# Tensor-engine idle products rolled into short loops with a wider moving operand, plus line wrapping in the routing code

A Trainium2 kernel in raw Bass, reviewed for correctness before it was run.

## The reference

~~~python
import numpy as np
import jax
import jax.numpy as jnp
def _softmax(x, axis=-1):
    return jax.nn.softmax(x, axis=axis)
def _gelu(x):
    return jax.nn.gelu(x, approximate=True)
def _silu(x):
    return jax.nn.silu(x)
def _sigmoid(x):
    return jax.nn.sigmoid(x)
def _layernorm(x, axis=-1, eps=1e-05):
    m = jnp.mean(x, axis=axis, keepdims=True)
    v = jnp.var(x, axis=axis, keepdims=True)
    return (x - m) / jnp.sqrt(v + eps)
def _scatter_add(tgt, idx, src, axis=0):
    return tgt.at[idx].add(src)
def _segment_sum(src, seg, n):
    return jax.ops.segment_sum(src, seg, n)
kernel_name = 'mk_prb_d1_jaxref_r8_fab4a4'
def setup_inputs(seed: int=0):
    np.random.seed(seed)
    _w = jnp.asarray
    def _L0_attn_setup():
        import jax, jax.numpy as jnp
        import numpy as np
        EPS = 1e-08
        GROUPS = 128
        def log_g(x):
            return jnp.where(x >= 0, jnp.log(jax.nn.relu(x) + 0.5 + EPS), -jax.nn.softplus(-x) + EPS)
        def grouped_linear(x, W):
            B, S, D = x.shape
            G = W.shape[0]
            xg = x.reshape(B, S, G, D // G)
            y = jnp.einsum('bsgi,goi->bsgo', xg, W)
            return y.reshape(B, S, -1)
        def parallel_scan_log(log_coeffs, log_values):
            a_star = jnp.cumsum(log_coeffs + EPS, axis=1)
            log_h0_plus_b_star = jax.lax.cumlogsumexp(log_values - a_star, axis=1)
            return jnp.exp(a_star + log_h0_plus_b_star)
        key = jax.random.key(seed)
        k_x, k_f, k_i, k_h = jax.random.split(key, 4)
        B, S, D, H = (4, 1024, 128, 128)
        din_g, dout_g = (D // GROUPS, H // GROUPS)
        fan_in = din_g
        bound = 1.0 / np.sqrt(fan_in)
        x_t = jax.random.normal(k_x, (B, S, D), dtype=jnp.float32)
        Wf = jax.random.uniform(k_f, (GROUPS, dout_g, din_g), jnp.float32, -bound, bound)
        Wi = jax.random.uniform(k_i, (GROUPS, dout_g, din_g), jnp.float32, -bound, bound)
        Wh = jax.random.uniform(k_h, (GROUPS, dout_g, din_g), jnp.float32, -bound, bound)
        return {'x_t': x_t, 'Wf': Wf, 'Wi': Wi, 'Wh': Wh}
    _L0_attn_in = _L0_attn_setup()
    def _L0_ffn_setup():
        import jax, jax.numpy as jnp
        import numpy as np
        TOP_K = 2
        key = jax.random.key(seed)
        ks = jax.random.split(key, 5)
        B, T, D, F, E = (4, 256, 128, 512, 8)
        s = 0.02
        return {'x': jax.random.normal(ks[0], (B, T, D), jnp.float32), 'gate_w': jax.random.normal(ks[1], (D, E), jnp.float32) * s, 'w1': jax.random.normal(ks[2], (E, D, F), jnp.float32) * s, 'w3': jax.random.normal(ks[3], (E, D, F), jnp.float32) * s, 'w2': jax.random.normal(ks[4], (E, F, D), jnp.float32) * s}
    _L0_ffn_in = _L0_ffn_setup()
    _d = {'L0_attn_x_t': _L0_attn_in['x_t'], 'L0_attn_Wf': _L0_attn_in['Wf'], 'L0_attn_Wi': _L0_attn_in['Wi'], 'L0_attn_Wh': _L0_attn_in['Wh'], 'L0_ffn_gate_w': _L0_ffn_in['gate_w'], 'L0_ffn_w1': _L0_ffn_in['w1'], 'L0_ffn_w3': _L0_ffn_in['w3'], 'L0_ffn_w2': _L0_ffn_in['w2']}
    _x0 = _d['L0_attn_x_t']
    _d['L0_attn_x_t'] = jax.random.normal(jax.random.fold_in(jax.random.key(seed), 1), (8, 256, 128), dtype=_x0.dtype)
    del _x0
    return _d
def reference(L0_attn_x_t, L0_attn_Wf, L0_attn_Wi, L0_attn_Wh, L0_ffn_gate_w, L0_ffn_w1, L0_ffn_w3, L0_ffn_w2):
    def _L0_attn_ref(x_t, Wf, Wi, Wh):
        import jax, jax.numpy as jnp
        import numpy as np
        EPS = 1e-08
        GROUPS = 128
        def log_g(x):
            return jnp.where(x >= 0, jnp.log(jax.nn.relu(x) + 0.5 + EPS), -jax.nn.softplus(-x) + EPS)
        def grouped_linear(x, W):
            B, S, D = x.shape
            G = W.shape[0]
            xg = x.reshape(B, S, G, D // G)
            y = jnp.einsum('bsgi,goi->bsgo', xg, W)
            return y.reshape(B, S, -1)
        def parallel_scan_log(log_coeffs, log_values):
            a_star = jnp.cumsum(log_coeffs + EPS, axis=1)
            log_h0_plus_b_star = jax.lax.cumlogsumexp(log_values - a_star, axis=1)
            return jnp.exp(a_star + log_h0_plus_b_star)
        f_gate = grouped_linear(x_t, Wf)
        i_gate = grouped_linear(x_t, Wi)
        hidden = grouped_linear(x_t, Wh)
        diff = jax.nn.softplus(-f_gate) - jax.nn.softplus(-i_gate)
        log_f = -jax.nn.softplus(diff)
        log_i = -jax.nn.softplus(-diff)
        log_values = log_i + log_g(hidden)
        h_t = parallel_scan_log(log_f, log_values)
        return h_t
    def _L0_ffn_ref(x, gate_w, w1, w3, w2):
        import jax, jax.numpy as jnp
        import numpy as np
        TOP_K = 2
        logits = jnp.einsum('btd,de->bte', x, gate_w)
        probs = jax.nn.softmax(logits, axis=-1)
        expert_weights, expert_indices = jax.lax.top_k(probs, TOP_K)
        expert_weights = expert_weights / expert_weights.sum(-1, keepdims=True)
        E = w1.shape[0]
        out = jnp.zeros_like(x)
        for i in range(E):
            wi = jnp.where(expert_indices == i, expert_weights, 0.0).sum(-1)
            h = jax.nn.silu(jnp.einsum('btd,df->btf', x, w1[i])) * jnp.einsum('btd,df->btf', x, w3[i])
            out = out + jnp.einsum('btf,fd->btd', h, w2[i]) * wi[..., None]
        return out
    x = L0_attn_x_t
    xn = _layernorm(x, axis=-1)
    x = x + _L0_attn_ref(xn, L0_attn_Wf, L0_attn_Wi, L0_attn_Wh) + _L0_ffn_ref(xn, L0_ffn_gate_w, L0_ffn_w1, L0_ffn_w3, L0_ffn_w2)
    return x
_drawn_inputs = setup_inputs
def setup_inputs(seed=0):
    import zlib
    import numpy as np
    out = dict(_drawn_inputs(seed))
    spreads = {}
    factors = {'L0_ffn_gate_w': 8.0,
     'L0_ffn_w1': 8.0,
     'L0_ffn_w3': 8.0,
     'L0_ffn_w2': 8.0,
     'L0_attn_Wf': 6.197,
     'L0_attn_Wi': 5.353}
    for name, (base, spread) in spreads.items():
        noise = np.random.default_rng([zlib.crc32(name.encode()), seed]).standard_normal(out[name].shape)
        drawn = base * np.exp(spread * noise) if base else spread * noise
        out[name] = jnp.asarray(drawn.astype(out[name].dtype))
    for name, factor in factors.items():
        out[name] = (out[name] * factor).astype(out[name].dtype)
    return out
~~~

## The kernel before

This version passed the check below.

Parts that the change does not touch are left out, as marked.

~~~python
from contextlib import ExitStack
import concourse.bass as bass
from concourse import mybir
ALU = mybir.AluOpType
ACT = mybir.ActivationFunctionType
AX = mybir.AxisListType
F32 = mybir.dt.float32
F16 = mybir.dt.float16
BF16 = mybir.dt.bfloat16
I32 = mybir.dt.int32
F32R = mybir.dt.float32r
P = 128
TOP_K = 2
LN_EPS = 1e-5
EPS = 1e-8
LOOP = 4
GATE_CAP = 40.0
MASKED = -3.0e38
WARM_START = 85
WARM_TURN = 6
WARM_INVERSE = 115
WARM_BLOCKS = 120
def bcast(ap, pattern, offset=0):
    return bass.AP(ap.tensor, ap.offset + offset, [list(ap.ap[0])] + pattern)
def mixed_layer(nc, x, Wf, Wi, Wh, gate_w, w1, w3, w2, out):
    B, S, D = x.shape
    E, _, F = w1.shape
    T = B * S
    NT = T // P
    FC = F // P
    NSET = TOP_K * NT
    NB = T * TOP_K // P + E - 1
    assert D == P and T <= 2 ** 11 and 2 * LOOP < NB and S == 2 * P
    ROW = D + TOP_K
    x_rows = x.rearrange("b (h p) d -> p (b h) d", p=P)
    out_rows = out.rearrange("b (h p) d -> p (b h) d", p=P)
    xn_rows = nc.dram_tensor("xn_rows", [T, ROW], F32).ap()
    y_rows = nc.dram_tensor("y_rows", [(TOP_K * NT + NB) * P, D], F32).ap()
    with ExitStack() as ctx:
        def sb(name, shape, dt=F32):
            return ctx.enter_context(nc.sbuf_tensor(name, shape, dt))
        def sem(name):
            return ctx.enter_context(nc.semaphore(name))
        W1, W3, W2 = 0, 1, 2
        HI, LO = 0, 1
# ... lines 46 to 49 left out
        minus_cols = sb("minus_cols", [P, 3])
        ident = sb("ident", [P, P])
        before = sb("before", [P, P], BF16)
        ones = sb("ones", [P, P], BF16)
        expert_worth = sb("expert_worth", [P, E])
        block_edge = sb("block_edge", [P, NT])
        block_no = sb("block_no", [P, NB])
        count_up = sb("count_up", [P, P])
        row_no = sb("row_no", [P, P, NSET], F16)
        block_no_of = sb("block_no_of", [P, NB, NSET], F16)
        token_no1 = sb("token_no1", [P, NSET], F16)
        dump_row = sb("dump_row", [P, NB])
        keep_going = sb("keep_going", [P, E, NT])
        xs = sb("xs", [P, NT, D])
# ... lines 64 to 73 left out
        best_worth = sb("best_worth", [P, NT])
        is_choice = sb("is_choice", [P, TOP_K, NT, E])
        chosen = sb("chosen", [P, NT, E], BF16)
        top_logit = sb("top_logit", [P, TOP_K, NT])
        picked = sb("picked", [P, TOP_K, NT, E])
        gap = sb("gap", [P, NT])
        gap_exp = sb("gap_exp", [P, NT])
        gap_sum = sb("gap_sum", [P, NT])
        count = sb("count", [P, E])
        over_edge = sb("over_edge", [P, E, NT])
        blocks = sb("blocks", [P, E])
        blocks_end = sb("blocks_end", [P, E])
        first_block = sb("first_block", [P, E])
        run_add = sb("run_add", [P, E, NT])
        tile_base = sb("tile_base", [P, E, NT])
        slot_of = sb("slot_of", [P, NT, E])
        slot = sb("slot", [P, NSET])
        slot_i = sb("slot_i", [P, NSET], I32)
        slot_block_i = sb("slot_block_i", [P, NSET], I32)
        slot_block = sb("slot_block", [P, NSET], F16)
        slot_row_i = sb("slot_row_i", [P, NSET], I32)
        slot_row = sb("slot_row", [P, NSET], F16)
        in_row = sb("in_row", [P, P, NSET], F16)
        in_block = sb("in_block", [P, NB, NSET], F16)
        inv1 = sb("inv1", [P, TOP_K, NB])
        second = sb("second", [P, NB])
        is_first = sb("is_first", [P, NB])
        any1 = sb("any1", [P, NB])
# ... lines 102 to 104 left out
        passed = sb("passed", [1, NB, E])
        expert_f = sb("expert_f", [1, NB])
        expert_at = sb("expert_at", [1, NB], I32)
        xnT = sb("xnT", [P, T])
        f_part = sb("f_part", [P, T])
# ... lines 110 to 121 left out
        yb = sb("yb", [P, LOOP, D])
        y_back_at = [raw[:, k * T:(k + 1) * T].rearrange("p (t d) -> p t d", d=D) for k in range(TOP_K)]
        bank = [ctx.enter_context(nc.psum_tensor(f"bank{n}", [P, 512], F32)) for n in range(8)]
        gate_ps, up_ps, hT_ps = bank[0:2], bank[2:4], bank[4]
        xgT_ps, y_ps, h_ps = bank[5][:, 0:P], bank[6][:, 0:2 * P], bank[7][:, 0:S]
        logits_ps, earlier_ps, total_ps = (bank[n][:, 0:NT * E] for n in (4, 5, 6))
        inverse_ps = bank[7][:, 0:TOP_K * NB]
        x_in = [sem(f"x_in{q}") for q in range(4)]
        cols_in = sem("cols_in")
# ... lines 131 to 148 left out
        counts_ready = sem("counts_ready")
        slot_ready = sem("slot_ready")
        gap_ready = sem("gap_ready")
        gap_exp_ready = sem("gap_exp_ready")
        share_step = sem("share_step")
# ... lines 154 to 157 left out
        index_ready = sem("index_ready")
        expert_ready = sem("expert_ready")
        hi_ready = sem("hi_ready")
        lo_ready = sem("lo_ready")
# ... lines 162 to 191 left out
        QT = NT // 4
        HT = NT // 2
        RAW = 4 * F
        NCONST = 9
# ... lines 196 to 209 left out
        def run_blocks(eng, body, lead):
            for b in range(lead):
                body(None, b)
            with eng.Fori(0, B) as g:
                for c in range(lead, lead + LOOP):
                    body(g, c)
# ... lines 216 to 245 left out
                sp.wait_ge(out_ready, q + 1)
                sp.dma_start(out_rows[:, q * QT:(q + 1) * QT, :], base[:, q * QT:(q + 1) * QT, :]
                             ).then_inc(out_stored, 16)
            sp.wait_ge(out_stored, 64)
        @block.gpsimd
        def _(pool):
            nc.gpsimd.iota(count_up[:, :], [[1, P]], base=0, channel_multiplier=0,
                           allow_small_or_imprecise_dtypes=True).then_inc(count_up_ready, 1)
            nc.gpsimd.memset(ident[:, :], 0.0).then_inc(consts_zero, 1)
            nc.gpsimd.memset(before[:, :], 1.0).then_inc(consts_zero, 1)
            nc.gpsimd.memset(keep_going[:, :, :], 1.0).then_inc(consts_zero, 1)
            nc.gpsimd.memset(ones[:, :], 1.0).then_inc(consts_ready, 1)
            pool.wait_ge(consts_zero, 3)
            nc.gpsimd.affine_select(out=ident[:, :], in_=ident[:, :], compare_op=ALU.not_equal, fill=1.0,
                                    base=0, pattern=[[-1, P]], channel_multiplier=1).then_inc(consts_ready, 1)
            nc.gpsimd.affine_select(out=before[:, :], in_=before[:, :], compare_op=ALU.is_gt, fill=0.0,
                                    base=0, pattern=[[1, P]], channel_multiplier=-1).then_inc(consts_ready, 1)
            nc.gpsimd.memset(keep_going[:, :, 0:1], 0.0).then_inc(consts_ready, 1)
            for tile, pattern, start, per_partition in (
                    (expert_worth[:, :], [[-1, E]], E, 0), (block_edge[:, :], [[P, NT]], 0, 0),
                    (block_no[:, :], [[1, NB]], 0, 0), (token_no1[:, :], [[0, TOP_K], [P, NT]], 1, 1), (dump_row[:, :], [[P, NB]], TOP_K * T + 1, 1)):
                nc.gpsimd.iota(tile, pattern, base=start, channel_multiplier=per_partition,
                               allow_small_or_imprecise_dtypes=True).then_inc(consts_ready, 1)
            pool.wait_ge(cols_in, 64)
            nc.gpsimd.tensor_scalar(minus_cols[:, :], gru_cols[:, :], -1.0, None, ALU.mult).then_inc(minus_ready, 1)
            def low_part(n):
                pool.wait_ge(hi_ready, n + 1)
                at = slice(n * RAW, (n + 1) * RAW)
                nc.gpsimd.tensor_tensor(split[:, LO, at], raw[:, n * RAW:(n + 1) * RAW],
                                        split[:, HI, at].bitcast(F32), ALU.subtract).then_inc(lo_ready, 1)
            for n in range(5):
                low_part(n)
            def gather(b):
                j = b % LOOP
                need(pool, xgT_ps_ready, None, b - LOOP)
                need(pool, slot_share_ready, None, b - LOOP)
                nc.gpsimd.indirect_dma_start(
                    xg[:, j, :], None, xn_rows, bass.IndirectOffsetOnAxis(ap=index[:, b, 0:1], axis=0)
                ).then_inc(gathered[j], 16)
            def scatter(b):
                need(pool, yb_ready, None, b)
# ... lines 287 to 303 left out
        def _(act):
# ... lines 305 to 309 left out
            def turned(q):
                act.wait_ge(xnT_ps_ready, q + 1)
                nc.scalar.activation(xnT[:, q * QT * P:(q + 1) * QT * P], bank[q][:, :], ACT.Copy
                                     ).then_inc(xnT_ready, 1)
            def std_of(h):
# ... lines 315 to 331 left out
            nc.scalar.preload_act_table_set("natural_log_exp_and_others")
            act.wait_ge(gap_ready, 1)
            nc.scalar.activation(gap_exp[:, :], gap[:, :], ACT.Exp).then_inc(gap_exp_ready, 1)
            high_part(4)
            act.wait_ge(capped, 8)
# ... lines 337 to 372 left out
        def _(dve):
# ... lines 374 to 378 left out
            def moments_of(h):
# ... lines 380 to 383 left out
                nc.vector.tensor_scalar(var[:, h * HT:(h + 1) * HT], moments[:, h * HT:(h + 1) * HT, 1], LN_EPS,
                                        None, ALU.add).then_inc(var_ready, 1)
            def normalised(h):
                at = slice(h * HT, (h + 1) * HT)
                dve.wait_ge(root_ready, h + 1)
                nc.vector.reciprocal(rstd[:, at], root[:, at]).then_inc(rstd_step, 1)
                dve.wait_ge(rstd_step, 4 * h + 1)
                nc.vector.tensor_tensor(newton[:, at], rstd[:, at], rstd[:, at], ALU.mult).then_inc(rstd_step, 1)
                dve.wait_ge(rstd_step, 4 * h + 2)
                nc.vector.scalar_tensor_tensor(out=newton[:, at], in0=var[:, at], scalar=-0.5, in1=newton[:, at],
                                               op0=ALU.mult, op1=ALU.mult).then_inc(rstd_step, 1)
                dve.wait_ge(rstd_step, 4 * h + 3)
                nc.vector.scalar_tensor_tensor(out=rstd[:, at], in0=newton[:, at], scalar=1.5, in1=rstd[:, at],
                                               op0=ALU.add, op1=ALU.mult).then_inc(rstd_step, 1)
                dve.wait_ge(rstd_step, 4 * h + 4)
                for q in (2 * h, 2 * h + 1):
                    for t in range(q * QT, (q + 1) * QT):
                        last = nc.vector.tensor_scalar(xn[:, t, 0:D], xs[:, t, :], moments[:, t, 0:1],
                                                       rstd[:, t:t + 1], ALU.subtract, ALU.mult)
                    last.then_inc(xn_ready, 1)
            stats_of(0)
# ... lines 405 to 409 left out
            def capped_gates(q):
                dve.wait_ge(xnT_ready, q + 1)
                at = slice(q * QT * P, (q + 1) * QT * P)
                for n, part in enumerate((f_part, i_part)):
                    nc.vector.tensor_scalar(part[:, at], xnT[:, at], minus_cols[:, n:n + 1], GATE_CAP, ALU.mult,
                                            ALU.min).then_inc(capped, 1)
            dve.wait_ge(minus_ready, 1)
# ... lines 417 to 422 left out
            for k, logits in enumerate((logits_ps.rearrange("p (t e) -> p t e", e=E), masked[:, :, :])):
                nc.vector.tensor_reduce(top_logit[:, k, :], logits, AX.X, ALU.max
                                        ).then_inc(routing_step, 1)
                dve.wait_ge(routing_step, 6 * k + 1)
                nc.vector.tensor_tensor(hits[:, :, :], logits, bcast(top_logit[:, k, :], [[1, NT], [0, E]]),
                                        ALU.is_equal).then_inc(routing_step, 1)
                dve.wait_ge(routing_step, 6 * k + 2)
                nc.vector.tensor_tensor(worth[:, :, :], hits[:, :, :], bcast(expert_worth[:, :], [[0, NT], [1, E]]),
                                        ALU.mult).then_inc(routing_step, 1)
                dve.wait_ge(routing_step, 6 * k + 3)
                nc.vector.tensor_reduce(best_worth[:, :], worth[:, :, :], AX.X, ALU.max).then_inc(routing_step, 1)
                dve.wait_ge(routing_step, 6 * k + 4)
                nc.vector.tensor_tensor(is_choice[:, k, :, :], worth[:, :, :],
                                        bcast(best_worth[:, :], [[1, NT], [0, E]]), ALU.is_equal
                                        ).then_inc(routing_step, 1)
                dve.wait_ge(routing_step, 6 * k + 5)
                if k == 0:
                    nc.vector.scalar_tensor_tensor(out=flat(masked[:, :, :]), in0=flat(is_choice[:, 0, :, :]),
                                                   scalar=MASKED, in1=logits_ps, op0=ALU.mult,
                                                   op1=ALU.add).then_inc(routing_step, 1)
                    dve.wait_ge(routing_step, 6)
            nc.vector.tensor_tensor(chosen[:, :, :], is_choice[:, 0, :, :], is_choice[:, 1, :, :], ALU.add
                                    ).then_inc(chosen_ready, 1)
            nc.vector.tensor_tensor(gap[:, :], top_logit[:, 1, :], top_logit[:, 0, :], ALU.subtract).then_inc(gap_ready, 1)
            dve.wait_ge(counts_ready, 1)
            nc.vector.tensor_reduce(count[:, :], total_ps.rearrange("p (t e) -> p e t", e=E), AX.X, ALU.add).then_inc(routing_step, 1)
            nc.vector.tensor_copy(run_add[:, :, 1:NT], total_ps.rearrange("p (t e) -> p e t", e=E)[:, :, 0:NT - 1]).then_inc(routing_step, 1)
            dve.wait_ge(routing_step, 12)
            nc.vector.tensor_tensor(over_edge[:, :, :], bcast(count[:, :], [[1, E], [0, NT]]),
                                    bcast(block_edge[:, :], [[0, E], [1, NT]]), ALU.is_gt).then_inc(routing_step, 1)
            dve.wait_ge(routing_step, 14)
            nc.vector.tensor_reduce(blocks[:, :], over_edge[:, :, :], AX.X, ALU.add).then_inc(routing_step, 1)
            dve.wait_ge(gap_exp_ready, 1)
            nc.vector.tensor_scalar(gap_sum[:, :], gap_exp[:, :], 1.0, None, ALU.add).then_inc(share_step, 1)
            dve.wait_ge(routing_step, 15)
            nc.vector.tensor_tensor_scan(blocks_end[:, :], ones[:, 0:E], blocks[:, :], 0.0, ALU.mult, ALU.add).then_inc(routing_step, 1)
            dve.wait_ge(share_step, 1)
            nc.vector.reciprocal(xn[:, :, D], gap_sum[:, :]).then_inc(share_step, 1)
            dve.wait_ge(routing_step, 16)
            nc.vector.tensor_tensor(first_block[:, :], blocks_end[:, :], blocks[:, :], ALU.subtract).then_inc(routing_step, 1)
            dve.wait_ge(routing_step, 17)
            nc.vector.tensor_scalar(run_add[:, :, 0], first_block[:, :], float(P), None, ALU.mult).then_inc(routing_step, 1)
            dve.wait_ge(share_step, 2)
            nc.vector.tensor_tensor(xn[:, :, D + 1], xn[:, :, D], gap_exp[:, :], ALU.mult).then_inc(share_step, 1)
            dve.wait_ge(routing_step, 18)
            nc.vector.tensor_tensor_scan(tile_base[:, :, :].rearrange("p e t -> p (e t)"),
                                         keep_going[:, :, :].rearrange("p e t -> p (e t)"),
                                         run_add[:, :, :].rearrange("p e t -> p (e t)"), 0.0, ALU.mult,
                                         ALU.add).then_inc(routing_step, 1)
            dve.wait_ge(routing_step, 19)
            nc.vector.tensor_tensor(slot_of[:, :, :], earlier_ps.rearrange("p (t e) -> p t e", e=E),
                                    tile_base[:, :, :].rearrange("p e t -> p t e"), ALU.add).then_inc(routing_step, 1)
            dve.wait_ge(routing_step, 20)
            nc.vector.tensor_tensor(picked[:, :, :, :].rearrange("p k t e -> p k (t e)"),
                                    is_choice[:, :, :, :].rearrange("p k t e -> p k (t e)"),
                                    bcast(slot_of[:, :, :], [[0, TOP_K], [1, NT * E]]), ALU.mult).then_inc(routing_step, 1)
            dve.wait_ge(routing_step, 21)
            nc.vector.tensor_reduce(slot[:, :].rearrange("p (k t) -> p k t", k=TOP_K), picked[:, :, :, :],
                                    AX.X, ALU.add).then_inc(routing_step, 1)
            dve.wait_ge(routing_step, 22)
            nc.vector.tensor_copy(slot_i[:, :], slot[:, :]).then_inc(routing_step, 1)
            dve.wait_ge(routing_step, 23)
            nc.vector.tensor_scalar(slot_row_i[:, :], slot_i[:, :], P - 1, None, ALU.bitwise_and).then_inc(slot_ready, 1)
            nc.vector.tensor_scalar(slot_block_i[:, :], slot_i[:, :], 7, None, ALU.logical_shift_right).then_inc(slot_ready, 1)
            dve.wait_ge(slot_ready, 2)
            nc.vector.tensor_copy(slot_row[:, :], slot_row_i[:, :]).then_inc(slot_ready, 1)
            nc.vector.tensor_copy(slot_block[:, :], slot_block_i[:, :]).then_inc(slot_ready, 1)
            dve.wait_ge(slot_ready, 4)
            dve.wait_ge(numbers_ready, 2)
            nc.vector.tensor_tensor(in_row[:, :, :], row_no[:, :, :], bcast(slot_row[:, :], [[0, P], [1, NSET]]),
                                    ALU.is_equal).then_inc(in_row_ready, 1)
            nc.vector.tensor_tensor(in_block[:, :, :], block_no_of[:, :, :],
                                    bcast(slot_block[:, :], [[0, NB], [1, NSET]]), ALU.is_equal
                                    ).then_inc(in_block_ready, 1)
            dve.wait_ge(in_block_ready, 1)
            nc.vector.tensor_tensor(in_block[:, :, :], in_block[:, :, :],
                                    bcast(token_no1[:, :], [[0, NB], [1, NSET]]), ALU.mult
                                    ).then_inc(in_block_ready, 1)
            nc.vector.tensor_tensor(passed[:, :, :], bcast(block_no[0:1, :], [[1, NB], [0, E]]),
                                    bcast(first_block[0:1, :], [[0, NB], [1, E]]), ALU.is_ge).then_inc(routing_step, 1)
            dve.wait_ge(routing_step, 24)
            nc.vector.tensor_reduce(expert_f[:, :], passed[:, :, :], AX.X, ALU.add).then_inc(routing_step, 1)
            dve.wait_ge(routing_step, 25)
            nc.vector.tensor_scalar(expert_at[:, :], expert_f[:, :], float(F), -float(F), ALU.mult, ALU.add).then_inc(expert_ready, 1)
            def softplus(h):
                for n, part in enumerate((f_part, i_part)):
                    dve.wait_ge(ln_ready, n + 1)
                    nc.vector.scalar_tensor_tensor(out=part[:, halves[h]], in0=xnT[:, halves[h]],
                                                   scalar=minus_cols[:, n:n + 1], in1=part[:, halves[h]],
                                                   op0=ALU.mult, op1=ALU.max).then_inc(softplus_ready, 1)
            def difference(h):
                dve.wait_ge(softplus_ready, 2 * h + 2)
                nc.vector.tensor_tensor(f_part[:, halves[h]], f_part[:, halves[h]], i_part[:, halves[h]],
                                        ALU.subtract).then_inc(diff_ready, 1)
            softplus(0)
            dve.wait_ge(inverse_ready, 1)
            nc.vector.tensor_copy(inv1[:, :, :].rearrange("p k b -> p (k b)"), inverse_ps).then_inc(routing_step, 1)
            dve.wait_ge(routing_step, 26)
            nc.vector.tensor_tensor(any1[:, :], inv1[:, 0, :], inv1[:, 1, :], ALU.add).then_inc(routing_step, 1)
            nc.vector.tensor_scalar(is_first[:, :], inv1[:, 1, :], 0.0, None, ALU.is_equal)
            nc.vector.tensor_scalar(second[:, :], inv1[:, 1, :], 0.0, float(T), ALU.is_gt, ALU.mult).then_inc(routing_step, 1)
            dve.wait_ge(routing_step, 28)
            nc.vector.tensor_scalar(index[:, :, 0], any1[:, :], -1.0, 0.0, ALU.add, ALU.max).then_inc(index_ready, 1)
            nc.vector.scalar_tensor_tensor(out=empty[:, :], in0=any1[:, :], scalar=0.0, in1=dump_row[:, :],
                                           op0=ALU.is_equal, op1=ALU.mult).then_inc(routing_step, 1)
            nc.vector.scalar_tensor_tensor(out=dest_a[:, :], in0=any1[:, :], scalar=-1.0, in1=second[:, :],
                                           op0=ALU.add, op1=ALU.add).then_inc(routing_step, 1)
            dve.wait_ge(routing_step, 30)
            nc.vector.tensor_tensor(index[:, :, 1], dest_a[:, :], empty[:, :], ALU.add).then_inc(index_ready, 1)
            difference(0)
            softplus(1)
            difference(1)
            def share_of(g, c):
                landed(dve, gathered, g, c)
                need(dve, hb_ready, g, c - 2)
                nc.vector.scalar_tensor_tensor(out=slot_share[:, c % 2:c % 2 + 1], in0=xg[:, c % LOOP, D:D + 1],
                                               scalar=is_first[:, bass.ds(number(g, c), 1)],
                                               in1=xg[:, c % LOOP, D + 1:D + 2], op0=ALU.mult, op1=ALU.max
                                               ).then_inc(slot_share_ready, 1)
            def xg_low(g, c):
                need(dve, xg_hi_ready, g, c)
                need(dve, up_done, g, c - 2)
                nc.vector.tensor_tensor(xg_lo[:, c % 2, :], xgT_ps, xg_hi[:, c % 2, :].bitcast(F32), ALU.subtract
                                        ).then_inc(xg_lo_ready, 1)
            def gated(g, c):
# ... lines 548 to 551 left out
                nc.vector.scalar_tensor_tensor(out=hb[:, c % 2, :], in0=silu[:, c % 2, :],
                                               scalar=slot_share[:, c % 2:c % 2 + 1], in1=up_ps[c % 2][:, :],
                                               op0=ALU.mult, op1=ALU.mult).then_inc(hb_ready, 1)
            def hT_low(g, c):
                need(dve, hT_hi_ready, g, c)
                need(dve, y_ps_ready, g, c - 2)
                nc.vector.tensor_tensor(hT_lo[:, c % 2, :], hT_ps[:, :], hT_hi[:, c % 2, :].bitcast(F32), ALU.subtract
                                        ).then_inc(hT_lo_ready, 1)
            def result(g, c):
                need(dve, y_ps_ready, g, c)
                landed(dve, scattered, g, c - LOOP)
                nc.vector.tensor_reduce(yb[:, c % LOOP, :], y_ps.rearrange("p (n d) -> p d n", n=2), AX.X, ALU.add
                                        ).then_inc(yb_ready, 1)
            def gate_parts(r):
                dve.wait_ge(hid_ready, 1)
                dve.wait_ge(update_ready, 2)
                seq = bass.ds(r * S, S)
                nc.vector.tensor_scalar(relu_seq[:, :], xnT[:, seq], gru_cols[:, 2:3], 0.0, ALU.mult, ALU.max
                                        ).then_inc(seq_step, 1)
                nc.vector.tensor_scalar(keep_seq[:, :], i_part[:, seq], -1.0 - EPS, 1.0 + EPS, ALU.mult, ALU.add
                                        ).then_inc(seq_step, 1)
                dve.wait_ge(seq_step, r * 4 + 1)
                nc.vector.scalar_tensor_tensor(out=value_seq[:, :], in0=hid[:, seq], scalar=0.5 + EPS,
                                               in1=relu_seq[:, :], op0=ALU.min, op1=ALU.add).then_inc(seq_step, 1)
            def scanned(r):
                dve.wait_ge(seq_step, r * 4 + 3)
                nc.vector.tensor_tensor(value_seq[:, :], value_seq[:, :], i_part[:, bass.ds(r * S, S)], ALU.mult
                                        ).then_inc(seq_step, 1)
                dve.wait_ge(seq_step, r * 4 + 4)
                nc.vector.tensor_tensor_scan(h_seq[:, :], keep_seq[:, :], value_seq[:, :], 0.0, ALU.mult, ALU.add
                                             ).then_inc(h_seq_ready, 1)
            def added(r):
                dve.wait_ge(h_ps_ready, r + 1)
                tiles = bass.ds(r * (S // P), S // P)
                nc.vector.tensor_tensor(base[:, tiles, :], h_ps.rearrange("p (t d) -> p t d", d=D), xs[:, tiles, :],
                                        ALU.add).then_inc(base_ready, 1)
            def dve_block(g, c):
                if g is not None or c < NB - 1:
# ... lines 590 to 601 left out
                    added(g)
            share_of(None, 0)
            xg_low(None, 0)
            run_blocks(dve, dve_block, LOOP + 2)
            hT_low(None, NB - 1)
            result(None, NB - 2)
            result(None, NB - 1)
            dve.wait_ge(base_ready, B)
            for k, pieces in ((0, 2), (1, 4)):
                for n in range(pieces):
                    tiles = slice(n * NT // pieces, (n + 1) * NT // pieces)
                    dve.wait_ge(y_back[2 * k + n], 16)
                    if k == 1:
                        dve.wait_ge(first_added, n // 2 + 1)
                    nc.vector.tensor_tensor(base[:, tiles, :], base[:, tiles, :], y_back_at[k][:, tiles, :], ALU.add
                                            ).then_inc(out_ready if k == 1 else first_added, 1)
        @block.tensor
        def _(pe):
            pe.wait_ge(consts_ready, NCONST)
            def stay_warm(count, idle_bank=7):
                for _ in range(count):
                    nc.tensor.matmul(bank[idle_bank][:, 3 * P:], ones[:, :], before[:, :], start=True, stop=True)
            def logits_of(q):
                pe.wait_ge(cols_in, 64)
                pe.wait_ge(xnT_ready, q + 1)
                for t in range(q * QT, (q + 1) * QT):
                    last = nc.tensor.matmul(logits_ps[:, t * E:(t + 1) * E], xnT[:, t * P:(t + 1) * P], gate_sb[:, :],
                                            start=True, stop=True)
                last.then_inc(logits_ready, 1)
            stay_warm(WARM_START)
            def turn_xn(q):
                pe.wait_ge(xn_ready, q + 1)
                for t in range(q * QT, (q + 1) * QT):
                    last = nc.tensor.transpose(bank[q][:, (t % QT) * P:(t % QT + 1) * P], xn[:, t, 0:D], ident[:, :])
                last.then_inc(xnT_ps_ready, 1)
            for q in range(4):
                turn_xn(q)
                if q % 2 == 1:
                    stay_warm(WARM_TURN)
                    logits_of(q - 1)
                    stay_warm(WARM_TURN)
                    logits_of(q)
                    stay_warm(WARM_TURN)
            pe.wait_ge(chosen_ready, 1)
            picks = chosen[:, :, :].rearrange("p t e -> p (t e)")
            nc.tensor.matmul(earlier_ps, before[:, :], picks, start=True, stop=True)
            nc.tensor.matmul(total_ps, ones[:, :], picks, start=True, stop=True).then_inc(counts_ready, 1)
            stay_warm(WARM_INVERSE)
            pe.wait_ge(in_row_ready, 1)
            pe.wait_ge(in_block_ready, 2)
            for k in range(TOP_K):
                for t in range(NT):
                    last = nc.tensor.matmul(inverse_ps[:, k * NB:(k + 1) * NB], in_row[:, :, k * NT + t],
                                            in_block[:, :, k * NT + t], start=(t == 0), stop=(t == NT - 1))
            last.then_inc(inverse_ready, 1)
            stay_warm(WARM_BLOCKS, 6)
            def weights_of(name, first, count):
                regs = [pe.alloc_register(f"{name}_at{n}") for n in range(count)]
                pe.reg_load(regs, expert_at[0:1, bass.ds(first, count)])
                return [pe.snap(reg, donate=True, min_val=0, max_val=(E - 1) * F) for reg in regs]
            def weights(part, at, width):
                return split[:, part, bass.ds(at, width)]
            def product(out_ps, j, at):
                nc.tensor.matmul(out_ps, xg_hi[:, j, :], weights(HI, at, F), start=True, stop=False)
                nc.tensor.matmul(out_ps, xg_hi[:, j, :], weights(LO, at, F), start=False, stop=False)
                return nc.tensor.matmul(out_ps, xg_lo[:, j, :], weights(HI, at, F), start=False, stop=True)
            def turn_x(g, c):
                landed(pe, gathered, g, c)
                need(pe, xg_lo_ready, g, c - 1)
                nc.tensor.transpose(xgT_ps, xg[:, c % LOOP, 0:D], ident[:, :]).then_inc(xgT_ps_ready, 1)
            def up(g, c, at):
                j = c % 2
                need(pe, xg_lo_ready, g, c)
                need(pe, silu_ready, g, c - 2)
                need(pe, hb_ready, g, c - 2)
                product(gate_ps[j][:, :], j, at + W1 * E * F).then_inc(gate_done, 1)
                product(up_ps[j][:, :], j, at + W3 * E * F).then_inc(up_done, 1)
            def turn_h(g, c):
                need(pe, hb_ready, g, c)
                need(pe, hT_lo_ready, g, c - 1)
                for f in range(FC):
                    last = nc.tensor.transpose(hT_ps[:, f * P:(f + 1) * P], hb[:, c % 2, f * P:(f + 1) * P],
                                               ident[:, :])
                last.then_inc(hT_ps_ready, 1)
            def down(g, c, at):
                j = c % 2
                need(pe, hT_lo_ready, g, c)
                need(pe, yb_ready, g, c - 1)
                for f in range(FC):
                    rows = slice(f * P, (f + 1) * P)
                    w_at = at + (W2 * E * F + f * D)
                    nc.tensor.matmul(y_ps.rearrange("p (n d) -> p n d", n=2), hT_hi[:, j, rows],
                                     split[:, :, bass.ds(w_at, D)], start=(f == 0), stop=False)
                    last = nc.tensor.matmul(y_ps[:, P:2 * P], hT_lo[:, j, rows], weights(HI, w_at, D),
                                            start=False, stop=(f == FC - 1))
                last.then_inc(y_ps_ready, 1)
            def turn_seq(r):
                pe.wait_ge(h_seq_ready, r + 1)
                for t in range(S // P):
                    last = nc.tensor.transpose(h_ps[:, t * P:(t + 1) * P], h_seq[:, t * P:(t + 1) * P], ident[:, :])
                last.then_inc(h_ps_ready, 1)
            def pe_block(g, c, weights_at):
                if g is not None or c > 1:
                    turn_h(g, c - 2)
                if g is None and c == 3:
                    pe.wait_ge(lo_ready, 6)
                if g is not None or c > 2:
                    down(g, c - 3, weights_at[-4])
                if g is not None and c % LOOP == 1:
                    turn_seq(g)
                if g is not None or c < NB - 1:
                    turn_x(g, c + 1)
                up(g, c, weights_at[-1])
            pe.wait_ge(expert_ready, 1)
            pe.wait_ge(index_ready, 1)
            pe.wait_ge(lo_ready, 4)
            lead = LOOP + 2
            weights_at = weights_of("first", 0, lead)
            turn_x(None, 0)
            stay_warm(WARM_BLOCKS // 8, 6)
            for c in range(lead):
                pe_block(None, c, weights_at[:c + 1])
            with pe.Fori(0, B) as g:
                weights_at = weights_of("turn", g * LOOP + (lead - 3), LOOP + 3)
                for c in range(lead, lead + LOOP):
                    pe_block(g, c, weights_at[:c - lead + 4])
            after = lead + LOOP * B
            weights_at = weights_of("last", after - 3, NB - after + 3)
            for c in range(after, NB):
                pe_block(None, c, weights_at[:c - after + 4])
            turn_h(None, NB - 2)
            down(None, NB - 3, weights_at[-3])
            turn_h(None, NB - 1)
            down(None, NB - 2, weights_at[-2])
            down(None, NB - 1, weights_at[-1])
_INS = ['L0_attn_x_t', 'L0_attn_Wf', 'L0_attn_Wi', 'L0_attn_Wh', 'L0_ffn_gate_w', 'L0_ffn_w1', 'L0_ffn_w3', 'L0_ffn_w2']
_OUTS = [((8, 256, 128), 'float32')]
def kernel(**inputs):
    import numpy as _np
    import concourse.bacc as _bacc
# ... lines 742 to 745 left out
    for name in _INS:
        a = _np.ascontiguousarray(inputs[name])
        arrays[f"in_{name}_dram"] = a
        args.append(nc.dram_tensor(f"in_{name}_dram", a.shape, _mybir.dt.from_np(a.dtype), kind="ExternalInput").ap())
    for i, (shape, dtype) in enumerate(_OUTS):
        dt = _mybir.dt.from_np(_np.dtype(dtype))
        args.append(nc.dram_tensor(f"out_{i}_dram", shape, dt, kind="ExternalOutput").ap())
# ... lines 753 to 757 left out
~~~

## The change

The filler matmuls that keep the PE clock warm now stream 256 columns each instead of 128, so about half as many cover the same time. Their moving operand is the fp32 identity read as bf16, and each writes the upper half of an idle PSUM bank. Long runs of them become a hardware loop of eight products per trip, with the remainder unrolled, which shortens the PE instruction stream. The rest wraps long lines, derives the shift of 7 from `P`, gives the last filler run its own constant, and moves the call `stay_warm(WARM_START)` below the definition of `turn_xn`.

~~~diff
--- before.py
+++ after.py
@@ -15,12 +15,14 @@
 EPS = 1e-8
 LOOP = 4
 GATE_CAP = 40.0
 MASKED = -3.0e38
-WARM_START = 85
-WARM_TURN = 6
-WARM_INVERSE = 115
-WARM_BLOCKS = 120
+WARM_LOOP = 8
+WARM_START = 43
+WARM_TURN = 3
+WARM_INVERSE = 58
+WARM_BLOCKS = 60
+WARM_FIRST = 7
 def bcast(ap, pattern, offset=0):
     return bass.AP(ap.tensor, ap.offset + offset, [list(ap.ap[0])] + pattern)
 def mixed_layer(nc, x, Wf, Wi, Wh, gate_w, w1, w3, w2, out):
     B, S, D = x.shape
@@ -262,9 +264,10 @@
                                     base=0, pattern=[[1, P]], channel_multiplier=-1).then_inc(consts_ready, 1)
             nc.gpsimd.memset(keep_going[:, :, 0:1], 0.0).then_inc(consts_ready, 1)
             for tile, pattern, start, per_partition in (
                     (expert_worth[:, :], [[-1, E]], E, 0), (block_edge[:, :], [[P, NT]], 0, 0),
-                    (block_no[:, :], [[1, NB]], 0, 0), (token_no1[:, :], [[0, TOP_K], [P, NT]], 1, 1), (dump_row[:, :], [[P, NB]], TOP_K * T + 1, 1)):
+                    (block_no[:, :], [[1, NB]], 0, 0), (token_no1[:, :], [[0, TOP_K], [P, NT]], 1, 1),
+                    (dump_row[:, :], [[P, NB]], TOP_K * T + 1, 1)):
                 nc.gpsimd.iota(tile, pattern, base=start, channel_multiplier=per_partition,
                                allow_small_or_imprecise_dtypes=True).then_inc(consts_ready, 1)
             pool.wait_ge(cols_in, 64)
             nc.gpsimd.tensor_scalar(minus_cols[:, :], gru_cols[:, :], -1.0, None, ALU.mult).then_inc(minus_ready, 1)
@@ -442,27 +445,33 @@
                                                    op1=ALU.add).then_inc(routing_step, 1)
                     dve.wait_ge(routing_step, 6)
             nc.vector.tensor_tensor(chosen[:, :, :], is_choice[:, 0, :, :], is_choice[:, 1, :, :], ALU.add
                                     ).then_inc(chosen_ready, 1)
-            nc.vector.tensor_tensor(gap[:, :], top_logit[:, 1, :], top_logit[:, 0, :], ALU.subtract).then_inc(gap_ready, 1)
+            nc.vector.tensor_tensor(gap[:, :], top_logit[:, 1, :], top_logit[:, 0, :], ALU.subtract
+                                    ).then_inc(gap_ready, 1)
             dve.wait_ge(counts_ready, 1)
-            nc.vector.tensor_reduce(count[:, :], total_ps.rearrange("p (t e) -> p e t", e=E), AX.X, ALU.add).then_inc(routing_step, 1)
-            nc.vector.tensor_copy(run_add[:, :, 1:NT], total_ps.rearrange("p (t e) -> p e t", e=E)[:, :, 0:NT - 1]).then_inc(routing_step, 1)
+            nc.vector.tensor_reduce(count[:, :], total_ps.rearrange("p (t e) -> p e t", e=E), AX.X, ALU.add
+                                    ).then_inc(routing_step, 1)
+            nc.vector.tensor_copy(run_add[:, :, 1:NT], total_ps.rearrange("p (t e) -> p e t", e=E)[:, :, 0:NT - 1]
+                                  ).then_inc(routing_step, 1)
             dve.wait_ge(routing_step, 12)
             nc.vector.tensor_tensor(over_edge[:, :, :], bcast(count[:, :], [[1, E], [0, NT]]),
                                     bcast(block_edge[:, :], [[0, E], [1, NT]]), ALU.is_gt).then_inc(routing_step, 1)
             dve.wait_ge(routing_step, 14)
             nc.vector.tensor_reduce(blocks[:, :], over_edge[:, :, :], AX.X, ALU.add).then_inc(routing_step, 1)
             dve.wait_ge(gap_exp_ready, 1)
             nc.vector.tensor_scalar(gap_sum[:, :], gap_exp[:, :], 1.0, None, ALU.add).then_inc(share_step, 1)
             dve.wait_ge(routing_step, 15)
-            nc.vector.tensor_tensor_scan(blocks_end[:, :], ones[:, 0:E], blocks[:, :], 0.0, ALU.mult, ALU.add).then_inc(routing_step, 1)
+            nc.vector.tensor_tensor_scan(blocks_end[:, :], ones[:, 0:E], blocks[:, :], 0.0, ALU.mult, ALU.add
+                                         ).then_inc(routing_step, 1)
             dve.wait_ge(share_step, 1)
             nc.vector.reciprocal(xn[:, :, D], gap_sum[:, :]).then_inc(share_step, 1)
             dve.wait_ge(routing_step, 16)
-            nc.vector.tensor_tensor(first_block[:, :], blocks_end[:, :], blocks[:, :], ALU.subtract).then_inc(routing_step, 1)
+            nc.vector.tensor_tensor(first_block[:, :], blocks_end[:, :], blocks[:, :], ALU.subtract
+                                    ).then_inc(routing_step, 1)
             dve.wait_ge(routing_step, 17)
-            nc.vector.tensor_scalar(run_add[:, :, 0], first_block[:, :], float(P), None, ALU.mult).then_inc(routing_step, 1)
+            nc.vector.tensor_scalar(run_add[:, :, 0], first_block[:, :], float(P), None, ALU.mult
+                                    ).then_inc(routing_step, 1)
             dve.wait_ge(share_step, 2)
             nc.vector.tensor_tensor(xn[:, :, D + 1], xn[:, :, D], gap_exp[:, :], ALU.mult).then_inc(share_step, 1)
             dve.wait_ge(routing_step, 18)
             nc.vector.tensor_tensor_scan(tile_base[:, :, :].rearrange("p e t -> p (e t)"),
@@ -481,10 +490,12 @@
                                     AX.X, ALU.add).then_inc(routing_step, 1)
             dve.wait_ge(routing_step, 22)
             nc.vector.tensor_copy(slot_i[:, :], slot[:, :]).then_inc(routing_step, 1)
             dve.wait_ge(routing_step, 23)
-            nc.vector.tensor_scalar(slot_row_i[:, :], slot_i[:, :], P - 1, None, ALU.bitwise_and).then_inc(slot_ready, 1)
-            nc.vector.tensor_scalar(slot_block_i[:, :], slot_i[:, :], 7, None, ALU.logical_shift_right).then_inc(slot_ready, 1)
+            nc.vector.tensor_scalar(slot_row_i[:, :], slot_i[:, :], P - 1, None, ALU.bitwise_and
+                                    ).then_inc(slot_ready, 1)
+            nc.vector.tensor_scalar(slot_block_i[:, :], slot_i[:, :], P.bit_length() - 1, None,
+                                    ALU.logical_shift_right).then_inc(slot_ready, 1)
             dve.wait_ge(slot_ready, 2)
             nc.vector.tensor_copy(slot_row[:, :], slot_row_i[:, :]).then_inc(slot_ready, 1)
             nc.vector.tensor_copy(slot_block[:, :], slot_block_i[:, :]).then_inc(slot_ready, 1)
             dve.wait_ge(slot_ready, 4)
@@ -502,9 +513,10 @@
                                     bcast(first_block[0:1, :], [[0, NB], [1, E]]), ALU.is_ge).then_inc(routing_step, 1)
             dve.wait_ge(routing_step, 24)
             nc.vector.tensor_reduce(expert_f[:, :], passed[:, :, :], AX.X, ALU.add).then_inc(routing_step, 1)
             dve.wait_ge(routing_step, 25)
-            nc.vector.tensor_scalar(expert_at[:, :], expert_f[:, :], float(F), -float(F), ALU.mult, ALU.add).then_inc(expert_ready, 1)
+            nc.vector.tensor_scalar(expert_at[:, :], expert_f[:, :], float(F), -float(F), ALU.mult, ALU.add
+                                    ).then_inc(expert_ready, 1)
             def softplus(h):
                 for n, part in enumerate((f_part, i_part)):
                     dve.wait_ge(ln_ready, n + 1)
                     nc.vector.scalar_tensor_tensor(out=part[:, halves[h]], in0=xnT[:, halves[h]],
@@ -519,9 +531,10 @@
             nc.vector.tensor_copy(inv1[:, :, :].rearrange("p k b -> p (k b)"), inverse_ps).then_inc(routing_step, 1)
             dve.wait_ge(routing_step, 26)
             nc.vector.tensor_tensor(any1[:, :], inv1[:, 0, :], inv1[:, 1, :], ALU.add).then_inc(routing_step, 1)
             nc.vector.tensor_scalar(is_first[:, :], inv1[:, 1, :], 0.0, None, ALU.is_equal)
-            nc.vector.tensor_scalar(second[:, :], inv1[:, 1, :], 0.0, float(T), ALU.is_gt, ALU.mult).then_inc(routing_step, 1)
+            nc.vector.tensor_scalar(second[:, :], inv1[:, 1, :], 0.0, float(T), ALU.is_gt, ALU.mult
+                                    ).then_inc(routing_step, 1)
             dve.wait_ge(routing_step, 28)
             nc.vector.tensor_scalar(index[:, :, 0], any1[:, :], -1.0, 0.0, ALU.add, ALU.max).then_inc(index_ready, 1)
             nc.vector.scalar_tensor_tensor(out=empty[:, :], in0=any1[:, :], scalar=0.0, in1=dump_row[:, :],
                                            op0=ALU.is_equal, op1=ALU.mult).then_inc(routing_step, 1)
@@ -618,23 +631,30 @@
         @block.tensor
         def _(pe):
             pe.wait_ge(consts_ready, NCONST)
             def stay_warm(count, idle_bank=7):
-                for _ in range(count):
-                    nc.tensor.matmul(bank[idle_bank][:, 3 * P:], ones[:, :], before[:, :], start=True, stop=True)
+                def idle_product():
+                    nc.tensor.matmul(bank[idle_bank][:, 2 * P:], ones[:, :], ident[:, :].bitcast(BF16), start=True,
+                                     stop=True)
+                if count >= WARM_LOOP:
+                    with pe.Fori(0, count // WARM_LOOP):
+                        for _ in range(WARM_LOOP):
+                            idle_product()
+                for _ in range(count % WARM_LOOP):
+                    idle_product()
             def logits_of(q):
                 pe.wait_ge(cols_in, 64)
                 pe.wait_ge(xnT_ready, q + 1)
                 for t in range(q * QT, (q + 1) * QT):
                     last = nc.tensor.matmul(logits_ps[:, t * E:(t + 1) * E], xnT[:, t * P:(t + 1) * P], gate_sb[:, :],
                                             start=True, stop=True)
                 last.then_inc(logits_ready, 1)
-            stay_warm(WARM_START)
             def turn_xn(q):
                 pe.wait_ge(xn_ready, q + 1)
                 for t in range(q * QT, (q + 1) * QT):
                     last = nc.tensor.transpose(bank[q][:, (t % QT) * P:(t % QT + 1) * P], xn[:, t, 0:D], ident[:, :])
                 last.then_inc(xnT_ps_ready, 1)
+            stay_warm(WARM_START)
             for q in range(4):
                 turn_xn(q)
                 if q % 2 == 1:
                     stay_warm(WARM_TURN)
@@ -717,9 +737,9 @@
             pe.wait_ge(lo_ready, 4)
             lead = LOOP + 2
             weights_at = weights_of("first", 0, lead)
             turn_x(None, 0)
-            stay_warm(WARM_BLOCKS // 8, 6)
+            stay_warm(WARM_FIRST, 6)
             for c in range(lead):
                 pe_block(None, c, weights_at[:c + 1])
             with pe.Fori(0, B) as g:
                 weights_at = weights_of("turn", g * LOOP + (lead - 3), LOOP + 3)
~~~

## The check

The check is the build for the chip, then a run in the instruction-level simulator with its race detector on. The run must end, and the outputs must be finite and agree with the reference within bounds. The ways it can end:

A. it passes
B. a data race: two accesses to the same memory (SBUF, PSUM or DRAM) that nothing orders, a PSUM bank conflict among them
C. a semaphore race: a wait that different increments can meet, or an increment or clear that is not ordered with a wait and can change what the wait sees
D. deadlock or hang: instructions wait on each other for ever, whether the build finds the cycle, the simulator stops, or the run times out
E. NaN or inf turns up in an output or on the way
F. wrong values: finite, but they differ from the reference by more than the check allows
G. a read of memory that was never written or still holds another tile's data, or an access out of bounds
H. the build refuses the kernel: no space, an operand or instruction that the hardware rules do not allow, or a check of the builder such as low-precision accumulation
I. the chip stops the program with an error

## The review, before the run

**PSUM columns and banks.** This is the largest risk, because the filler output grows from `3 * P:` to `2 * P:`, columns 256 to 511.
- Bank 7 holds `h_ps = bank[7][:, 0:S]` with S = 256, and `inverse_ps` in columns 0 to 77 (NB = 32 + 7 = 39, TOP_K * NB = 78). Both end at or before column 255.
- Bank 6 holds `y_ps` in columns 0 to 255 and `total_ps` in columns 0 to 127. Nothing overlaps, and 256 fp32 columns from column 256 stay inside one 2 KiB bank.

**Bank conflicts with another engine.** Disjoint columns do not suffice here, so order matters.
- START and TURN fillers use bank 7 while ACT evacuates banks 0 to 3 and DVE reads logits in bank 4.
- INVERSE fillers use bank 7 while DVE reads `total_ps` (bank 6) and `earlier_ps` (bank 5).
- BLOCKS fillers use bank 6 while DVE copies `inverse_ps` from bank 7. DVE's reads of `total_ps` finished before `dve.wait_ge(routing_step, 14)`. PE has passed `pe.wait_ge(in_block_ready, 2)`, which DVE signals later.
- `WARM_FIRST` also uses bank 6, before any `y_ps` product exists. The next PE write to bank 7 is `turn_seq`, behind `h_seq_ready`.

This engine order is the same as before the change.

**Accumulation bits.** `start=True` clears the bits of the whole bank.
- Bank 7 fillers all precede the `inverse_ps` groups in PE order. Once those groups open, fillers use bank 6.
- Bank 6 fillers end before the first `down`, whose f = 0 product opens its group with `start`. No open group loses its bits.

**Moving operand.** `ident` is [128, 128] fp32 with a contiguous row, so a bf16 view has 256 elements, matching the output width.
- fp32 1.0 is 0x3F800000, whose halves read as bf16 1.0 and 0.0. fp32 0.0 gives two zeros. Every product is finite and is never read.
- Both operands are bf16 and N = 256 is within 512.
- `ident` is written by Pool's memset and `affine_select`. `pe.wait_ge(consts_ready, NCONST)` waits for 9 increments: `ones`, `ident`, `before`, `keep_going` and five iotas make 9. No partial set reaches 9.

**Loop counts.**
- 43 = 5 × 8 + 3, 58 = 7 × 8 + 2 and 60 = 7 × 8 + 4. The runs of 3 and 7 take no loop, so a zero-trip loop never arises.
- The body has no wait and no increment, so no semaphore value depends on the trip count.
- `pe.Fori` with `nc.tensor.matmul` inside is the form the main block loop already uses. The loop variable is unused, and loops are not nested.
- Repeated writes to the same columns come from one engine in program order, as in the unrolled version.

**Closures and order.** `stay_warm(WARM_START)` moves below the definition of `turn_xn` but is still emitted before its first call. Each `last.then_inc` attaches to a transpose or matmul in its own function, so a filler cannot capture it.

**Other edits.** `P.bit_length() - 1` is 8 − 1 = 7, the old shift. The wrapped lines keep operands, operators and semaphores. `WARM_BLOCKS // 8` was replaced by `WARM_FIRST`, and no other use of the old expression appears in the shown code.

**Timing.** 43 × 256 columns replace 85 × 128, and the other long runs scale alike. Cross-engine order rests on semaphores, so filler length should not matter.

**Least trust.** `ident[:, :].bitcast(BF16)` deserves the least. Every other shown bitcast keeps the element size. If the builder did not scale the last dimension, the 128-wide operand would not match the 256-wide output and the build would refuse it. The explicit 2P output width fits a scaling bitcast. After that comes how the race detector treats the added loops, but the main loop already exercises that.

Chances: A 90%, B 3%, C 1%, D 1%, E 0.5%, F 1%, G 0.5%, H 2.5%, I 0.5%.

Forecast: A.

## The result

The version passed the check.

## Which parts matter

Each of these was run through the same check:

- the change without its part at lines 446 to 458 (from `nc.vector.tensor_tensor(gap[:, :], top_logit[:, 1, :], top_logit[:, 0,`) of the kernel before: passed the check
- the change without its part at lines 462 to 486 (from `nc.vector.tensor_tensor(first_block[:, :], blocks_end[:, :], blocks[:,`) of the kernel before: passed the check
- the change without its part at lines 506 to 523 (from `nc.vector.tensor_scalar(expert_at[:, :], expert_f[:, :], float(F), -fl`) of the kernel before: passed the check

## Why

The version passed, and the code shown accounts for it as far as it goes. The edit that matters is inside `stay_warm`.

**Shapes.** `ident` is a [128, 128] fp32 tile, so `ident[:, :].bitcast(BF16)` has 256 bf16 elements per row. The output `bank[idle_bank][:, 2 * P:]` is columns 256 to 511, also 256 wide and ending at the bank's last fp32 column. Keeping the old start `3 * P:` with the new operand would have left 128 output columns for 256 moving ones (not run). The passing build shows that the bitcast was accepted.

**Values.** fp32 1.0 is 0x3F800000, whose halves read as bf16 1.0 and 0.0, and fp32 0.0 gives two zeros. The products are finite and no shown code reads them.

**Initialisation.** Pool fills `ident` with a memset and then an `affine_select` that counts on `consts_ready`. `pe.wait_ge(consts_ready, NCONST)` waits for 9: `ones`, `ident`, `before`, `keep_going` and five iotas. All nine increments are needed, so the fill is complete before the first idle product. A wait on `consts_zero` alone would have let PE read `ident` while Pool was still rewriting it (not run).

**Banks.** Disjoint columns are not the protection. The Trainium skill's page "PSUM — Partial Sum Buffer" says that two engines collide on a bank and 32-partition quadrant even at different columns. The choice of idle bank and the semaphores protect instead.
- Until the inverse products, fillers use bank 7, while the shown readers use banks 0 to 6.
- After the inverse products, DVE reads `inverse_ps` in bank 7, and `stay_warm(WARM_BLOCKS, 6)` has moved to bank 6.
- DVE's reads of `total_ps` in bank 6 are over by then. The routing loop makes 11 increments of `routing_step`, the count reduce and the `run_add` copy make 13, and `over_edge` makes 14. DVE waits for 14 well before it raises `in_block_ready` to 2, which PE awaits.

Dropping the argument 6 from that call would have put filler writes into the bank that DVE is reading (not run).

**Accumulation.** Each filler has `start=True`, which by the same page clears the written-bits of the whole bank in the quadrants it writes. Bank 7 fillers precede the `inverse_ps` groups in PE order, and bank 6 fillers precede the first `down`. A filler on bank 7 placed between the `t` steps of an open inverse group would have lost partial sums (not run).

**Loops.** 43 is 5 trips of 8 plus 3, 58 is 7 trips plus 2, and 60 is 7 trips plus 4. Counts 3 and 7 miss the guard `if count >= WARM_LOOP:` and are unrolled, so no loop has zero trips. The body neither waits nor increments, so no semaphore value depends on the trips.

**The rest.** Three runs, each leaving out one stretch of the DVE edits, also passed. They cover most of the line wraps and `P.bit_length() - 1`, which is 8 − 1 = 7, the old shift.

**Not settled.** No run isolates the loops, the wider operand, the smaller counts or the moved `stay_warm(WARM_START)`. The bank reading covers shown code only; much of ACT's code is left out. Whether the fillers still keep the clock warm is not shown.

## On a chip

A pass here does not show that about half as many fillers, now partly in loops, still keep the PE clock ungated on a chip. The Trainium skill's page "TensorE: Matmul & The Clock Gate" says that the gate follows a free-running activity window whose phase varies from run to run. The correctness argument rests on the semaphores and the PE program order in the code and not on filler time, but nothing shown is a chip run.

## The review in hindsight

The forecast was right. The deciding step was to set column overlap aside with "Disjoint columns do not suffice here, so order matters" and then name, for each filler run, its bank and, for all but `WARM_FIRST`, what DVE or ACT reads meanwhile. The chain through `dve.wait_ge(routing_step, 14)` and `pe.wait_ge(in_block_ready, 2)` closed the bank 6 case.

It also checked the new operand's bits, width and initialisation separately, and it worked out the trip counts with remainders. The place it trusted least, the bitcast, is settled as far as the build goes, since the build took it.

One statement is firmer than the code shown: "Every other shown bitcast keeps the element size." The declarations of `split`, `xg_hi` and `hT_hi` are among the left-out lines, so that was inferred. It was the review's reason for trusting the bitcast least, but the forecast of a pass did not rest on it.

## What to carry to other kernels

When filler matmuls change width or operand, check that the reinterpreted operand matches the output width, that the output stays in one bank, that the operand's bits are finite, and that its writer's semaphore is awaited. Then list for each filler run which engine reads which PSUM bank at that time, because disjoint columns of one bank do not prevent a collision. Check also that no filler with `start=True` falls inside an open accumulation group of its bank. When straight runs become loops, count trips and remainder, and confirm that the body holds no semaphore operation, or account for each one over all trips.
